# A change to a kernel

A Trainium2 kernel in raw Bass. Each change is traced through the code before it is run; then its result is given, and at the end why.

## The inputs

From the reference program:

~~~python
kernel_name = 'mk_vit_tower_cls_d1_tok_img1024_r4_9eadd8'
~~~

The reference program's inputs, by name, type and shape:

~~~text
x: float32 [8, 256, 256, 1]
cls_tok: float32 [1, 1, 256]
L0_tok_Wa: float32 [1024, 1]
L0_tok_ba: float32 [1]
L0_tok_Wd1: float32 [3072, 3]
L0_tok_bd1: float32 [3]
L0_tok_Wd2: float32 [12288, 3]
L0_tok_bd2: float32 [3]
L0_tok_Wd3: float32 [49152, 3]
L0_tok_bd3: float32 [3]
L0_attn_W_qkv: float32 [4, 256, 3072]
L0_attn_W_r: float32 [4, 256, 1024]
L0_attn_W_o: float32 [4, 1024, 256]
L0_attn_u: float32 [16, 64]
L0_attn_v: float32 [16, 64]
L0_attn_ln1_g: float32 [4, 256]
L0_attn_ln1_b: float32 [4, 256]
L0_attn_W_ff1: float32 [4, 256, 1024]
L0_attn_b_ff1: float32 [4, 1024]
L0_attn_W_ff2: float32 [4, 1024, 256]
L0_attn_b_ff2: float32 [4, 256]
L0_attn_ln2_g: float32 [4, 256]
L0_attn_ln2_b: float32 [4, 256]
L0_ffn_macro_w: float32 [256, 4]
L0_ffn_micro_w: float32 [4, 256, 2]
L0_ffn_gate_w: float32 [8, 256, 512]
L0_ffn_up_w: float32 [8, 256, 512]
L0_ffn_down_w: float32 [8, 512, 256]
~~~

## The kernel

This version passes the check below. Parts that the changes do not touch are left out, as marked.

~~~python
from contextlib import ExitStack
import numpy as np
import concourse.bass as bass
from concourse import mybir
F32 = mybir.dt.float32
F16 = mybir.dt.float16
I32 = mybir.dt.int32
ALU = mybir.AluOpType
ACT = mybir.ActivationFunctionType
AX = mybir.AxisListType
P = 128
B = 8
IMG = 256
D = IMG
KC = D // P
S = IMG + 1
CLS = IMG
L, H, DH, DF = 4, 16, 64, 1024
HD = H * DH
NP = HD // P
QT = 2
FC = DF // P
EPS = 1e-5
WS = 16.0
NT = B * QT + 1
E_N, E_F, E_G, E_K = 8, 512, 4, 2
# ... lines 27 to 30 left out
C_QKV, C_R, C_1, C_O, C_2 = 0, 6144, 8192, 10240, 12288
# ... lines 32 to 34 left out
G1, B1, G2, B2, BF2, BF1 = 0, 2, 4, 6, 8, 10
PAR_COLS = 18
BF1W = PAR_COLS
PAR_ALL = BF1W + FC
# ... lines 39 to 63 left out
def token_stage(nc, io, keep):
    NS = 3
    with ExitStack() as ctx:
# ... lines 67 to 74 left out
        bias = sb("gate_bias", [P, 10])
        scale = sb("gate_scale", [P, 10])
# ... lines 77 to 100 left out
        bank = [ctx.enter_context(nc.psum_tensor(f"ta{i}", [P, 512], F32)) for i in range(8)]
        ident, W, u16, wm, rT2, kr16, sel, res_w, par_all, par, cc = (keep[k] for k in (
            "ident", "w", "u16", "wm", "rT2", "kr16", "sel", "res_w", "par_all", "par", "cc"))
# ... lines 104 to 121 left out
        def _(sp):
# ... lines 123 to 126 left out
            sp.dma_start(bias[:, :], io["gate_bias"].partition_broadcast(P)).then_inc(wd_in, 16)
            sp.dma_start(ident[:, :], io["c_ident"]).then_inc(small_in, 16)
            sp.dma_start(cls_row[:, :], io["cls_tok"].partition_broadcast(B)).then_inc(small_in, 16)
            for dst, src in ((uv[:, :, :], io["uv"]), (hmask[:, :, :], io["c_hmask"]), (r_f[:, :, :], io["c_rT"]),
                             (sel[:, :, :], io["c_sel"]), (par_all[:, :, 0:PAR_COLS], io["par"]),
# ... lines 132 to 148 left out
        def _(pool):
# ... lines 150 to 155 left out
            for a, b_, v in ((0, 1, -0.125), (1, 4, 0.125), (4, 7, 0.25), (7, 10, 0.5)):
                pool.memset(scale[:, a:b_], v).then_inc(const_ok, 1)
# ... lines 158 to 160 left out
            step(pool.tensor_scalar(u16[:, :], uv[:, 0, :], WS, None, ALU.mult))
            step(pool.tensor_tensor(uv[:, 1, :], uv[:, 1, :], uv[:, 0, :], ALU.subtract))
            step(pool.tensor_scalar(uv[:, 1, :], uv[:, 1, :], WS, None, ALU.mult))
            step(pool.tensor_tensor(wm[:, :, :], hmask[:, :, :], uv[:, 1, :].unsqueeze(2).broadcast_to([P, NP, 32]), ALU.mult))
            step(pool.tensor_scalar(rT2[:, 0, :, :], r_f[:, :, :], 1.0, None, ALU.mult))
            step(pool.tensor_tensor(rT2[:, 1, :, :], r_f[:, :, :], rT2[:, 0, :, :], ALU.subtract))
            step(pool.tensor_scalar(res_w[:, 0, :], ident[:, :], WS, -WS / D, ALU.mult, ALU.add))
            step(pool.memset(res_w[:, 1, :], -WS / D))
            for i in range(BY_POOL):
                t, c = wst[:, i % NS, :], slice(i * 2048, (i + 1) * 2048)
                pool.wait_ge(w_hi, i + 1)
                pool.tensor_tensor(W[:, 1, c], t, W[:, 0, c], ALU.subtract).then_inc(w_lo, 1)
        @block.scalar
        def _(act):
# ... lines 175 to 181 left out
            def weights_hi(i):
# ... lines 183 to 186 left out
                if i < BY_POOL:
                    act.activation(t, t, ACT.Copy, scale=WS).then_inc(w_scaled, 1)
                    act.wait_ge(w_scaled, i + 1)
                    act.activation(hi, t, ACT.Copy).then_inc(w_hi, 1)
                else:
                    act.activation(hi, t, ACT.Copy, scale=WS).then_inc(w_hi, 1)
# ... lines 193 to 213 left out
            act.activation(rstd[:, 1, :], rstd[:, 0, :], ACT.Exp, scale=-0.5).then_inc(y0_ok, 1)
# ... lines 215 to 222 left out
        def _(v):
# ... lines 224 to 235 left out
            def split_weights(i):
# ... lines 237 to 240 left out
                v.scalar_tensor_tensor(W[:, 1, c], wst[:, i % NS, :], WS, W[:, 0, c],
                                       ALU.mult, ALU.subtract).then_inc(w_lo_v, 1)
            v.wait_ge(img_in, 16)
            src = img[:, :, :, :]
            for lv in range(3):
# ... lines 246 to 248 left out
                step(v.tensor_tensor(hi, src[:, :, :, 0:2 * c:2], src[:, :, :, 1:2 * c:2], ALU.subtract))
                d = det[lv][:, :, :, :].rearrange("p b k (r c) -> p b k r c", c=c)
                for out, x, op in ((app[lv][:, :, :, :], lo, ALU.add), (d[:, :, 0], lo, ALU.subtract),
                                   (d[:, :, 1], hi, ALU.add), (d[:, :, 2], hi, ALU.subtract)):
# ... lines 253 to 270 left out
            step(v.tensor_tensor(z[:, :, :], bank[0][:, 0:B * 10].rearrange("p (b m) -> p b m", m=10), bc(scale[:, :], 10), ALU.mult))
            step(v.tensor_scalar(bias[:, 0:1], bias[:, 0:1], -1.0, None, ALU.mult))
            step(v.tensor_tensor(z[:, :, :], z[:, :, :], bc(bias[:, :], 10), ALU.add))
            z3 = z[:, :, 1:10].rearrange("p b (l k) -> p b l k", k=3)
            step(v.tensor_reduce(top[:, :, :], z3, AX.X, ALU.max))
            v.tensor_tensor(z3, z3, top[:, :, :].unsqueeze(3).broadcast_to([P, B, 3, 3]), ALU.subtract).then_inc(logit_ok, 1)
# ... lines 277 to 295 left out
            for lv in (2, 1, 0):
# ... lines 297 to 300 left out
                for out, x, y in ((lo, a, d[:, :, 0]), (hi, d[:, :, 1], d[:, :, 2])):
                    step(v.tensor_tensor(out[:, :, 0:r:2, :], x, y, ALU.add), False)
                    step(v.tensor_tensor(out[:, :, 1:r:2, :], x, y, ALU.subtract), False)
# ... lines 304 to 306 left out
                step(v.tensor_tensor(dst[:, :, :, 1:2 * c:2], lo, hi, ALU.subtract))
# ... lines 308 to 313 left out
            step(v.tensor_scalar(par_all[:, :, BF1W:BF1W + FC], par_all[:, :, BF1:BF1 + FC], WS, None, ALU.mult))
            step(v.tensor_copy(par[:, :], par_all[:, 0, :]))
# ... lines 316 to 320 left out
            for b in range(B + 1):
# ... lines 322 to 327 left out
                v.tensor_tensor(dst, src, hi, ALU.subtract).then_inc(lo_ok, 1)
# ... lines 329 to 332 left out
        def _(pe):
# ... lines 334 to 338 left out
            for j in range(NP):
                if j >= 2:
                    pe.wait_ge(kr_ok, j - 1)
                for i, (k, a, m) in enumerate((k, a, m) for k in range(KC) for a, m in ((0, 0), (0, 1), (1, 0))):
                    c = C_R + k * HD + j * P
# ... lines 344 to 367 left out
def layer_norm_rows(v, step, x, out, stats, mv, rstd, var_ok, y0_ok):
# ... lines 369 to 381 left out
    for t in range(NT):
        step(v.tensor_scalar(out[0:rows(t), t, :], x[0:rows(t), t, :], mv[0:rows(t), t, 0:1], rstd[0:rows(t), 1, t:t + 1],
                             ALU.subtract, ALU.mult), t == NT - 1)
# ... lines 385 to 402 left out
VBD_COPY = H * HD + H * DH
VBD_IMAGE = 3 * VBD_COPY
def vbd_rows(vbd, b, j):
    return vbd[b, :].rearrange("(c n) -> c n", c=3)[:, 4 * j * HD:4 * (j + 1) * HD].rearrange("c (i n) -> c i n", i=4)
def vbd_diagonal(vbd, copy):
    first = copy * VBD_COPY
    return vbd[:, first:first + H * (HD + DH)].rearrange("b (h n) -> b h n", h=H)[:, :, 0:DH]
class Kind:
    def __init__(self, first, last, last_layer, opening, final):
        self.first, self.last, self.last_layer = first, last, last_layer
        self.ln2 = not opening
        self.next = not final
# ... lines 415 to 417 left out
MIDDLE = Kind(False, False, False, False, False)
# ... lines 419 to 427 left out
ORDER = tuple(range(C_R // SPLIT, C_1 // SPLIT)) + tuple(range(C_R // SPLIT)) + tuple(range(C_1 // SPLIT, PLAIN))
def kind_of(g):
# ... lines 430 to 434 left out
    return CLOSING if b == B - 1 else MIDDLE
def chunk_plan(b, kind):
    if kind.first:
        return (("we", None, E_CHUNKS, False),)
    if kind is MIDDLE:
        return (("w", PLAIN + (b - 1) * 2, 2, True), ("w", (b - 1) * 6, 6, False))
    if kind is CLOSING:
        return (("w", PLAIN + 12, 2, True), ("w", 36, 4, False), ("w", PLAIN + 14, 2, True))
    if kind is TAIL:
        return (("we", L * E_CHUNKS + (b - 1) * 8, 8, False),)
    return ()
# ... lines 446 to 449 left out
def attention_stage(nc, io, keep):
    with ExitStack() as ctx:
        sb = lambda n, s, d=F32: ctx.enter_context(nc.sbuf_tensor(n, s, d))
        sem = lambda n: ctx.enter_context(nc.semaphore(n))
        W, ident, hcls, u16, wm, rT2, kr16, sel, res_w, par_all, par, cc = (keep[k] for k in (
            "w", "ident", "hcls", "u16", "wm", "rT2", "kr16", "sel", "res_w", "par_all", "par", "cc"))
# ... lines 456 to 466 left out
        vs = sb("vs", [P, 2, QT, HD], F16)
        vbd = sb("vbd", [P, HD], F16)
# ... lines 469 to 479 left out
        hid = pt[:, 0:4, :, :, :].rearrange("p h t k s -> p (h t k s)").rearrange("p (t f s) -> p t f s", t=2, f=FC)
# ... lines 481 to 484 left out
        vcl = o2[0:B, :, :, :].rearrange("b t c s -> b (t c s)")[:, 0:2 * HD].rearrange("b (t n) -> b t n", t=2)
        x = sb("x", [P, KC, S])
        sq = sb("sq", [P, KC, S])
        y = sb("y", [P, S])
        t1 = sb("t1", [P, S])
        rel = sb("rel", [P, 2, S])
# ... lines 491 to 494 left out
        bank = [ctx.enter_context(nc.psum_tensor(f"bk{i}", [P, 512], F32)) for i in range(8)]
# ... lines 496 to 501 left out
        w_sem = {n: sem(n) for n in ("w_qk_in", "w_v_in", "w_r_in", "w_o_in", "w_1_in", "w_2_in")}
        vcls_done, kr_done, cc_done, proj_done, v_done = map(sem, ("vcls_done", "kr_done", "cc_done", "proj_done", "v_done"))
# ... lines 504 to 506 left out
        vcls_hi, kr_ok, q_ok, v_hi, ecol_ok = map(sem, ("vcls_hi", "kr_ok", "q_ok", "v_hi", "ecol_ok"))
        e_ok, ec_ok, p_hi, pc_hi, key_hi, rb_ok, o_hi = map(sem, ("e_ok", "ec_ok", "p_hi", "pc_hi", "key_hi", "rb_ok", "o_hi"))
        sq1_ok, ln1_ok, y1_ok, z1_hi, relu_ok, ff1_hi = map(sem, ("sq1_ok", "ln1_ok", "y1_ok", "z1_hi", "relu_ok", "ff1_hi"))
        sq2_ok, ln2_ok, y2_ok, z2_hi = map(sem, ("sq2_ok", "ln2_ok", "y2_ok", "z2_hi"))
        cc_ok, vcls_lo, k_ok, v_lo = map(sem, ("cc_ok", "vcls_lo", "k_ok", "v_lo"))
        qbd_ok, sc_ok, s_ok, p_lo, pc_lo, rs_ok, key_lo, on_ok, o_lo = map(sem, (
            "qbd_ok", "sc_ok", "s_ok", "p_lo", "pc_lo", "rs_ok", "key_lo", "on_ok", "o_lo"))
        par_ok, x1_ok, sum1_ok, newton1, z1_ok, z1_lo, rel_ok, ff1_lo = map(sem, (
            "par_ok", "x1_ok", "sum1_ok", "newton1", "z1_ok", "z1_lo", "rel_ok", "ff1_lo"))
        x2_ok, sum2_ok, vy_ok, sum_ok, mean_ok = map(sem, ("x2_ok", "sum2_ok", "vy_ok", "chunk_sum_ok", "chunk_mean_ok"))
        proj_hi, proj_lo, newton2, scaled2, z2_ok, z2_lo, hcls_ok = map(sem, (
            "proj_hi", "proj_lo", "newton2", "scaled2", "z2_ok", "z2_lo", "hcls_ok"))
        split_in = [sem("split_in0"), sem("split_in1")]
        split_out = [sem("split_out0"), sem("split_out1")]
        scaled, split_hi, split_lo = map(sem, ("scaled", "split_hi", "split_lo"))
        CONST = 6
        SCORE = 1.0 / (DH ** 0.5 * WS * WS)
        block = ctx.enter_context(nc.Block())
        TERMS = ((0, 0), (0, 1), (1, 0))
        OB = (7, 0, 2)
        RB = (1, 6)
        VB = (6, 7, 0, 1)
        FB = (2, 6, 7)
        wcol = lambda t, base, k, n, m: W[:, t, base + k * n + m * P:base + k * n + (m + 1) * P]
        chunk_at = lambda s: s // 2 + NP * (s % 2)
        def slots(h, kind):
# ... lines 533 to 542 stand in the diff
            sp.dma_start(flat(hin), io["hd"][0]).then_inc(hin_in, 16)
            sp.dma_start(lo_row[:, :], io["c_lo_row"]).then_inc(lo_row_in, 16)
            sp.wait_ge(const_ok, CONST)
            for b in range(B):
                sp.dma_start(io["vbd"][b, :].rearrange("(p n) -> p n", p=3 * (H + 1)), vbd[0:3 * (H + 1), :]).then_inc(zero_out, 16)
            sp.wait_ge(zero_out, 16 * B)
            count = sp.alloc_register("sp_count")
            def hold(signal, n):
                if not isinstance(n, int):
                    sp.reg_mov(count, n)
                    n = count
                sp.wait_ge(const_ok, CONST)
                sp.wait_ge(signal, n)
            def store_vcls(atl):
                hold(vcls_lo, atl(2, 2))
                for copy, t in enumerate((0, 0, 1)):
                    sp.dma_start(vbd_diagonal(io["vbd"], copy), vcl[:, t, :].rearrange("b (h d) -> b h d", h=H)).then_inc(vbd_out, 16)
                hold(vbd_out, atl(48, 48))
            def stack(at, part):
                hold(proj_lo, at(16, 8 * part + 8))
                if not isinstance(at.g, int) or at.g:
                    hold(s_done, at(32, 16 * part - 16))
                c0 = NP // 2 * part
                for a in range(2):
                    rows = slice(64 * a, 64 * a + 64)
                    for dst, src, lo in ((qs, rq, (0, 1)), (kh, rk, (0, 0)), (kl, rk, (1, 1))):
                        for half in range(2):
                            sp.dma_start(dst[64 * half:64 * half + 64, 2 * c0 + a:2 * c0 + NP:2, :],
                                         src[rows, lo[half], c0:c0 + NP // 2, :]).then_inc(stack_in, 16)
            def chunk_list(l, b, kind):
                out = []
                for name, base, n, _ in chunk_plan(b, kind):
                    for i in range(n):
                        if name == "we":
                            j = (l * E_CHUNKS if base is None else base) + i
                            out.append((io["we"][j], io["we_split"][j]))
                        else:
                            j = base + i if base + i >= PLAIN else ORDER[base + i]
                            out.append((io["w"][l + 1, j], io["w_split"][l + 1, :, :, bass.ds(j * SPLIT, SPLIT)]))
                return out
            def load_w(name, a, b, layer):
                sp.dma_start(W[:, :, a:b], io["w_split"][layer, :, :, a:b]).then_inc(w_sem[name], 16)
            def load_vbd(g):
                hold(o_done, 8 * g)
                for j in range(4):
# ... lines 588 to 593 stand in the diff
                sp.dma_start(flat(hres), io["hd"][g % B]).then_inc(hres_in, 16)
            def body(at, l, b, kind):
                n0 = chunks_before(at, l, kind)
                at1 = At(sp, at.g + 1)
                plan = chunk_list(l, b, kind)
                after = kind_of(at.g + 1) if kind.next else None
                def load_chunk(c):
                    hold(split_lo, n0 * 2 + (c - 1) if c >= 2 else n0 * 2)
                    sp.dma_start(wf[:, c % 2, :], plan[c][0]).then_inc(split_in[c % 2], 16)
                def store_chunk(c):
                    hold(split_lo, n0 * 2 + (c + 1))
                    sp.dma_start(plan[c][1], wh[:, c % 2, :, :]).then_inc(split_out[c % 2], 16)
                    if c + 2 < len(plan):
                        load_chunk(c + 2)
                if kind is CLOSING:
                    for k in range(KC):
                        c = C_QKV + k * 3 * HD + 2 * HD
                        load_w("w_v_in", c, c + HD, l + 1)
                for c in range(2 if plan else 0):
                    load_chunk(c)
                if kind.entry:
                    load_w("w_o_in", C_O, C_2, l)
                    load_w("w_1_in", C_1, C_O, l)
                    hold(ff2_done, at(2, 0))
                    load_w("w_2_in", C_2, W_COLS, l)
                if kind is MIDDLE and b == B - 2:
                    for i in range(2):
                        hold(split_out[i], n0 * 16)
                    load_w("w_r_in", C_R, C_1, l + 1)
                if kind.next and not kind.closing:
                    stack(at1, 0)
                if kind.ln2:
                    store(at, (B if kind.entry else b) - 1)
                if kind.closing:
                    stack(at1, 0)
# ... lines 629 to 640 stand in the diff
                if kind.next:
                    if not after.entry:
# ... lines 643 to 648 stand in the diff
                    load_hres(at.g + 1)
                if kind is CLOSING or (kind is MIDDLE and b == B - 2):
                    for i in range(2):
                        hold(split_out[i], (n0 + len(plan) // 2) * 16)
            def store(at, b):
                hold(z2_lo, at(2, 0))
                hold(hd_out, at(16, -16))
                sp.dma_start(io["hd"][b], flat(hout)).then_inc(hd_out, 16)
            store_vcls(At(sp, 0))
            for part in range(2):
                stack(At(sp, 0), part)
            load_vbd(0)
            load_hres(0)
            load_hin(0)
            iterations(sp, body)
            store(At(sp, L * B), B - 1)
            sp.wait_ge(hd_out, 16 * L * B)
# ... lines 666 to 668 left out
        def _(pool):
# ... lines 670 to 676 left out
            def split_projection(at, s):
                j = chunk_at(s)
                dst = rq if j < NP else rk
                n = at.put(count, 8, s // 2 + 1)
                pool.wait_ge(const_ok, CONST)
                pool.wait_ge(q_ok if j < NP else k_ok, n)
                pool.tensor_scalar(dst[:, 0, j % NP, :], rel[:, s % 2, :], 1.0, 1.0, ALU.mult, ALU.mult).then_inc(proj_hi, 1)
                pool.wait_ge(proj_hi, at(16, s + 1))
                pool.tensor_tensor(dst[:, 1, j % NP, :], rel[:, s % 2, :], dst[:, 0, j % NP, :], ALU.subtract).then_inc(proj_lo, 1)
# ... lines 686 to 694 left out
            def ln2_normalise(at):
                for k in range(KC):
                    pool.wait_ge(newton2, at(3, 0))
                    pool.tensor_tensor(x[:, k, :], x[:, k, :], y[:, :], ALU.mult).then_inc(scaled2, 1)
            def ln2_gain(at):
                for k in range(KC):
                    n = at.put(count, 2, k - 1)
                    pool.wait_ge(const_ok, CONST)
                    pool.wait_ge(scaled2, n)
                    pool.tensor_scalar(x[:, k, :], x[:, k, :], par[:, G2 + k:G2 + k + 1], par[:, B2 + k:B2 + k + 1],
                                       ALU.mult, ALU.add).then_inc(z2_ok, 1)
            def ln2_lo(at, b):
                for k in range(KC):
                    pool.wait_ge(z2_hi, at(2, k - 1))
                    pool.tensor_tensor(hout[:, 1, k, :], x[:, k, :], hout[:, 0, k, :], ALU.subtract).then_inc(z2_lo, 1)
                n = at.put(count, 2, 0)
# ... lines 711 to 721 stand in the diff
                            centred_before += 1
                            m = at.put(count2, 2, centred_before - 2)
                        pool.wait_ge(const_ok, CONST)
                        pool.wait_ge(split_in[i], count)
                        if centred:
                            pool.wait_ge(mean_ok, m)
                            pool.tensor_scalar(wf[:, i, :], wf[:, i, :], WS, row_mean[:, i:i + 1], ALU.mult, ALU.add).then_inc(scaled, 1)
                        else:
                            pool.tensor_scalar(wf[:, i, :], wf[:, i, :], WS, 1.0, ALU.mult, ALU.mult).then_inc(scaled, 1)
                        pool.reg_mov(count, n0 * 2 + (c + 1))
                        pool.reg_mov(count2, n0 * 16 + 16 * (c // 2))
                        pool.wait_ge(const_ok, CONST)
                        pool.wait_ge(scaled, count)
                        pool.wait_ge(split_out[i], count2)
                        pool.tensor_scalar(wh[:, i, 0, :], wf[:, i, :], 1.0, 1.0, ALU.mult, ALU.mult).then_inc(split_hi, 1)
                        pool.wait_ge(split_hi, n0 * 2 + (c + 1))
                        pool.tensor_tensor(wh[:, i, 1, :], wf[:, i, :], wh[:, i, 0, :], ALU.subtract).then_inc(split_lo, 1)
                        c += 1
            for s in range(2 * NP):
                split_projection(At(pool, 0), s)
            def body(at, l, b, kind):
                at1 = At(pool, at.g + 1)
                for h in range(H):
                    for s in slots(h, kind):
                        split_projection(at1, s)
                    if h == 3 and kind.ln2:
                        ln2_newton(at)
                    if h == 4 and kind.ln2:
                        ln2_normalise(at)
                    if h == 5 and kind.ln2:
# ... lines 752 to 759 stand in the diff
            ln2_gain(At(pool, L * B))
            ln2_lo(At(pool, L * B), B - 1)
        @block.tensor
        def _(pe):
            mm = pe.matmul
            count = pe.alloc_register("pe_count")
            def project(at, s):
                if s >= 2 or not isinstance(at.g, int) or at.g:
                    pe.wait_ge(q_ok if s % 2 == 0 else k_ok, at(8, s // 2))
                for i, (k, (a, m)) in enumerate((k, t) for k in range(KC) for t in TERMS):
                    r = mm(bank[4 + s % 2][:, 0:S], wcol(a, C_QKV, k, 3 * HD, chunk_at(s)), hin[:, m, k, :], start=i == 0, stop=i == 5)
                r.then_inc(proj_done, 1)
            def project_r(atl, j):
                if j >= 2:
                    pe.wait_ge(kr_ok, atl(8, j - 1))
                for i, (k, (a, m)) in enumerate((k, t) for k in range(KC) for t in TERMS):
                    r = mm(bank[4 + j % 2][:, 0:S], wcol(a, C_R, k, HD, j), rT2[:, m, k, :], start=i == 0, stop=i == 5)
                r.then_inc(kr_done, 1)
            def project_v(at, u):
                tt, half = divmod(u, 2)
                c0 = C_QKV + 2 * HD + half * 512
                for i, (k, (a, m)) in enumerate((k, t) for k in range(KC) for t in TERMS):
                    r = mm(bank[VB[u]][:, :], hin[:, m, k, tt * P:(tt + 1) * P],
                           W[:, a, c0 + k * 3 * HD:c0 + k * 3 * HD + 512], start=i == 0, stop=i == 5)
                r.then_inc(v_done, 1)
            def class_v():
                for half in range(2):
                    c0 = C_QKV + 2 * HD + half * 512
                    for i, (k, (a, m)) in enumerate((k, t) for k in range(KC) for t in TERMS):
                        r = mm(bank[6 + half][0:B, :], hcls[:, m, k, :], W[:, a, c0 + k * 3 * HD:c0 + k * 3 * HD + 512],
# ... lines 790 to 822 left out
            for s in range(2 * NP):
                project(first, s)
# ... lines 825 to 827 left out
            def body(at, l, b, kind):
                at1 = At(pe, at.g + 1)
# ... lines 830 to 840 left out
                for h in range(H):
# ... lines 842 to 854 left out
                    if 0 in slots(h, kind):
                        pe.wait_ge(hin_in, at(16, 32))
                        if kind.closing:
                            pe.wait_ge(kr_ok, atl(8, 8))
                            pe.wait_ge(w_sem["w_qk_in"], atl1(32, 0))
                    for s in slots(h, kind):
                        project(at1, s)
# ... lines 862 to 911 left out
                if kind.entry:
                    pe.wait_ge(w_sem["w_o_in"], atl(16, 0))
                for m_ in range(KC):
                    for i, k in ((i, k) for i in range(2) for k in range(KC)):
                        mm(bank[4 + m_][:, 0:S], res_w[:, int(k != m_), :], hres[:, i, k, :], start=i + k == 0, stop=False)
                    for c in range(NP):
                        if m_ == 0:
                            pe.wait_ge(o_lo, at(8, c + 1))
                        for i, (a, m) in enumerate(TERMS):
                            r = mm(bank[4 + m_][:, 0:S], wcol(a, C_O, c, D, m_), o2[:, m, c, :], start=False, stop=(c == NP - 1 and i == 2))
                    r.then_inc(wo_done, 1)
                if kind.closing:
                    pe.wait_ge(w_sem["w_v_in"], atl1(32, 0))
                if kind.next:
                    project_v(at1, 0)
                variance(sum1_ok, at(1, 1), 3, var1_done)
# ... lines 928 to 933 stand in the diff
                for j in range(FC):
                    if kind.next and 1 <= j <= 2:
                        pe.wait_ge(v_lo, at1(4, j))
                    if j >= 3:
                        pe.wait_ge(ff1_hi, at(8, j - 2))
                        if j % 2:
                            pe.wait_ge(rel_ok, at(4, (j - 3) // 2 + 1))
                    for i, (k, (a, m)) in enumerate((k, t) for k in range(KC) for t in TERMS):
                        r = mm(bank[FB[j % 3]][:, 0:S], wcol(a, C_1, k, DF, j), hmid[:, m, k, :], start=i == 0, stop=i == 5)
# ... lines 943 to 948 stand in the diff
                            pe.wait_ge(ff1_lo, at(8, c + 1))
                        for i, (a, m) in enumerate(TERMS):
                            r = mm(bank[4 + m_][:, 0:S], wcol(a, C_2, c, D, m_), hid[:, m, c, :], start=c + i == 0, stop=(c == FC - 1 and i == 2))
                    r.then_inc(ff2_done, 1)
            iterations(pe, body)
            variance(sum2_ok, L * B, 7, var2_done)
        @block.scalar
        def _(act):
            def take_q(at, s):
                act.wait_ge(proj_done, at(16, s + 1))
                if s or not isinstance(at.g, int) or at.g:
                    act.wait_ge(proj_lo, at(16, s - 1))
                j = chunk_at(s)
                act.activation(rel[:, s % 2, :], bank[4 + s % 2][:, 0:S], ACT.Identity, bias=u16[:, j:j + 1]).then_inc(q_ok, 1)
            def v_part(at, u):
                act.wait_ge(v_done, at(4, u + 1))
# ... lines 965 to 970 left out
            def first_rstd(var_done, n, bk, log_ok, y_ok):
                act.wait_ge(var_done, n)
                act.activation(y[:, :], bank[bk][:, 0:S], ACT.Ln, bias=eps[:, 0:1]).then_inc(log_ok, 1)
                act.wait_ge(log_ok, n)
                act.activation(y[:, :], y[:, :], ACT.Exp, scale=-0.5).then_inc(y_ok, 1)
# ... lines 976 to 994 left out
            for s in range(0, 2 * NP, 2):
                take_q(first, s)
# ... lines 997 to 1004 left out
            def body(at, l, b, kind):
                at1, atl, atl1 = At(act, at.g + 1), At(act, l), At(act, l + 1)
                act.wait_ge(sc_ok, at(1, 1))
                act.activation(ec[:, :], ec[:, :], ACT.Exp, bias=nbc[:, 0:1], scale=-1.0, accum_out=sumc[:, 0:1]).then_inc(ec_ok, 1)
                for h in range(H):
                    for qt in range(QT):
                        act.wait_ge(s_ok, at(32, 2 * h + qt + 1))
                        act.activation(E[:, h % 2, qt, :], E[:, h % 2, qt, :], ACT.Exp, bias=nb[:, 2 * h + qt:2 * h + qt + 1],
                                       scale=-1.0, accum_out=sums[:, qt, h:h + 1]).then_inc(e_ok, 1)
                    for s in slots(h, kind):
                        if s % 2 == 0:
                            take_q(at1, s)
# ... lines 1017 to 1037 left out
                for c in range(NP):
                    act.wait_ge(rb_done, at(8, c + 1))
                    if c >= 2:
                        act.wait_ge(on_ok, at(8, c - 1))
                    act.activation(sq[:, c % 2, :], bank[RB[c % 2]][:, 0:S], ACT.Copy, scale=1.0 / WS).then_inc(rb_ok, 1)
                    if c:
                        o_part(at, c - 1)
                o_part(at, NP - 1)
                for m in range(KC):
                    act.wait_ge(wo_done, at(2, m + 1))
                    act.activation(sq[:, m, :], bank[4 + m][:, 0:S], ACT.Square, scale=1.0 / WS).then_inc(sq1_ok, 1)
                if kind.next:
                    v_part(at1, 0)
                first_rstd(var1_done, at(1, 1), 3, ln1_ok, y1_ok)
                if kind.next:
                    v_part(at1, 1)
                for k in range(KC):
# ... lines 1055 to 1070 stand in the diff
            iterations(act, body)
            first_rstd(var2_done, L * B, 7, ln2_ok, y2_ok)
            ln2_hi(At(act, L * B))
        @block.vector
        def _(v):
            count = v.alloc_register("dve_count")
            def take_k(at, s):
                j = chunk_at(s)
                v.wait_ge(proj_done, at(16, s + 1))
                v.wait_ge(proj_lo, at(16, s - 1))
                v.tensor_tensor(rel[:, s % 2, :], bank[4 + s % 2][:, 0:S], kr16[:, j - NP, :], ALU.add).then_inc(k_ok, 1)
            def v_part(at, u):
                v.wait_ge(v_hi, at(4, u + 1))
                tt, half = divmod(u, 2)
                c = slice(half * 512, half * 512 + 512)
                v.tensor_tensor(vs[:, 1, tt, c], bank[VB[u]][:, :], vs[:, 0, tt, c], ALU.subtract).then_inc(v_lo, 1)
            def class_v(atl):
                for half in range(2):
                    v.wait_ge(vcls_hi, atl(2, half + 1))
                    c = slice(half * 512, half * 512 + 512)
                    v.tensor_tensor(vcl[:, 1, c], bank[6 + half][0:B, :], vcl[:, 0, c], ALU.subtract).then_inc(vcls_lo, 1)
            def class_q(at):
                v.wait_ge(proj_lo, at(16, 16))
# ... lines 1094 to 1105 left out
            def sum_squares(ready, n, done):
                v.wait_ge(ready, n)
                v.tensor_tensor(t1[:, :], sq[:, 0, :], sq[:, 1, :], ALU.add).then_inc(done, 1)
# ... lines 1109 to 1114 left out
            for s in range(1, 2 * NP, 2):
                take_k(first, s)
# ... lines 1117 to 1119 left out
            def p_part(at, h):
                v.wait_ge(p_hi, at(16, h + 1))
                v.tensor_tensor(pt[:, h, 1, :, 0:IMG], bank[2 + h % 2][:, :].rearrange("p (k s) -> p k s", k=QT),
                                pt[:, h, 0, :, 0:IMG], ALU.subtract).then_inc(p_lo, 1)
# ... lines 1124 to 1126 left out
            def o_part(at, c):
                v.wait_ge(o_hi, at(8, c + 1))
                v.tensor_tensor(o2[:, 1, c, :], x[:, c % 2, :], o2[:, 0, c, :], ALU.subtract).then_inc(o_lo, 1)
            def chunk_mean(at, l, kind, c, k):
# ... lines 1131 to 1135 left out
                v.tensor_scalar(row_mean[:, i:i + 1], row_mean[:, i:i + 1], -WS / SPLIT, None, ALU.mult).then_inc(mean_ok, 1)
            def body(at, l, b, kind):
                at1, atl, atl1 = At(v, at.g + 1), At(v, l), At(v, l + 1)
# ... lines 1139 to 1144 left out
                for h in range(H):
# ... lines 1146 to 1156 left out
                    for s in slots(h, kind):
                        if s % 2:
                            take_k(at1, s)
# ... lines 1160 to 1163 left out
                    if h == 3:
                        v.wait_ge(pc_hi, at(1, 1))
                        v.tensor_tensor(by_quad(pt[:, :, 1, :, CLS]), class_rows(bank[6][:, 0:QT * P].rearrange("p (k w) -> p k w", k=QT)),
                                        by_quad(pt[:, :, 0, :, CLS]), ALU.subtract).then_inc(pc_lo, 1)
# ... lines 1168 to 1189 left out
                if kind is MIDDLE or kind is CLOSING:
                    chunk_mean(at, l, kind, 0, 0)
                    chunk_mean(at, l, kind, 1, 1)
                for c in range(NP):
# ... lines 1194 to 1197 left out
                    v.tensor_tensor(x[:, c % 2, :], bank[OB[c % 3]][:, 0:S], sq[:, c % 2, :], ALU.mult).then_inc(on_ok, 1)
# ... lines 1199 to 1201 left out
                if kind.entry:
                    v.wait_ge(z2_lo, at(2, 0))
                    v.tensor_copy(par[:, :], par_all[:, l, :]).then_inc(par_ok, 1)
                    v.wait_ge(par_ok, atl(1, 0))
                v.wait_ge(o_lo, at(8, 8))
                for m in range(KC):
                    if m == KC - 1:
                        sum_squares(sq1_ok, at(2, 2), sum1_ok)
                    v.wait_ge(sq1_ok, at(2, m + 1))
                    v.tensor_scalar(x[:, m, :], bank[4 + m][:, 0:S], 1.0 / WS, None, ALU.mult).then_inc(x1_ok, 1)
                if kind.next:
                    v_part(at1, 0)
                variance_y(y1_ok, at(1, 1), 3, newton1)
                v.wait_ge(newton1, at(3, 1))
                v.scalar_tensor_tensor(t1[:, :], t1[:, :], -0.5, y[:, :], ALU.mult, ALU.mult).then_inc(newton1, 1)
                v.wait_ge(newton1, at(3, 2))
                v.scalar_tensor_tensor(y[:, :], t1[:, :], 1.5, y[:, :], ALU.add, ALU.mult).then_inc(newton1, 1)
                v.wait_ge(newton1, at(3, 3))
                v.wait_ge(x1_ok, at(2, 2))
                for k in range(KC):
                    v.scalar_tensor_tensor(x[:, k, :], x[:, k, :], par[:, G1 + k:G1 + k + 1], y[:, :], ALU.mult, ALU.mult).then_inc(z1_ok, 1)
                for k in range(KC):
                    v.wait_ge(z1_hi, at(2, k + 1))
                    v.scalar_tensor_tensor(hmid[:, 1, k, :], x[:, k, :], par[:, B1 + k:B1 + k + 1], hmid[:, 0, k, :],
# ... lines 1226 to 1231 stand in the diff
                def hidden_lo(j):
# ... lines 1233 to 1247 stand in the diff
                hidden_lo(FC - 1)
                if kind.next:
                    v_part(at1, 2)
                    v_part(at1, 3)
                    class_q(at1)
                v.wait_ge(z1_lo, at(2, 2))
                for m in range(KC):
                    if m == KC - 1:
                        sum_squares(sq2_ok, at(2, 2), sum2_ok)
                    v.wait_ge(sq2_ok, at(2, m + 1))
                    v.tensor_scalar(x[:, m, :], bank[4 + m][:, 0:S], 1.0 / WS, par[:, BF2 + m:BF2 + m + 1], ALU.mult, ALU.add).then_inc(x2_ok, 1)
            iterations(v, body)
            variance_y(y2_ok, L * B, 7, vy_ok)
def expert_stage(nc, io, keep):
    with ExitStack() as ctx:
        sb = lambda n, s, d=F32: ctx.enter_context(nc.sbuf_tensor(n, s, d))
        sem = lambda n: ctx.enter_context(nc.semaphore(n))
# ... lines 1265 to 1307 left out
        hid = sb("hidden", [P, E_K, 2, E_F], F16)
        bank = [ctx.enter_context(nc.psum_tensor(f"ex{i}", [P, 512], F32)) for i in range(8)]
# ... lines 1310 to 1339 left out
        def _(sp):
# ... lines 1341 to 1352 left out
            def hold(signal, n):
                if not isinstance(n, int):
                    sp.reg_mov(count, n)
                    n = count
                sp.wait_ge(zero_ok, ZEROS)
                sp.wait_ge(signal, n)
            def load(j, parity):
                sp.dma_start(xs[:, parity, :], io["xs"][bass.ds(j * P, P), :]).then_inc(xs_in[parity], 16)
            def tile(at, parity, last):
                if not isinstance(at.g, int):
                    hold(x_done, at(1, 1))
                    hold(h_ok[1], at(1, 1))
                    load(at(1, 2), parity)
                hold(y_ok, at(1, 1))
# ... lines 1367 to 1378 left out
        def _(pool):
# ... lines 1380 to 1396 left out
        def _(act):
# ... lines 1398 to 1401 left out
            act.activation(rstd[:, 1, :], rstd[:, 0, :], ACT.Exp, scale=-0.5).then_inc(y0_ok, 1)
# ... lines 1403 to 1409 left out
            act.activation(s_[:, 0:NT - 1, :], bank[1][:, 0:(NT - 1) * n].rearrange("p (t n) -> p t n", n=n), ACT.Exp, scale=-1.0 / WS).then_inc(rexp_ok, 1)
            act.activation(s_[0:B, NT - 1, :], bank[1][0:B, (NT - 1) * n:NT * n], ACT.Exp, scale=-1.0 / WS).then_inc(rexp_ok, 1)
# ... lines 1412 to 1415 left out
            def silu(at, k):
                act.wait_ge(gu_done[k], at(1, 1))
                act.wait_ge(h_ok[k], at(1, 0))
                act.activation(gs[:, k, :], bank[2 * k][:, :], ACT.Silu, scale=1.0 / WS).then_inc(silu_ok[k], 1)
            def hidden_hi(at, k):
                act.wait_ge(t_done[k], at(1, 1))
                act.activation(hid[:, k, 0, :], bank[4 + k][:, :], ACT.Copy).then_inc(hid_hi[k], 1)
# ... lines 1423 to 1435 left out
        def _(v):
# ... lines 1437 to 1444 left out
            step(v.tensor_scalar(rw[:, :, :], rw[:, :, :], WS, None, ALU.mult))
            step(v.tensor_copy(rw2[:, 0, :, :], rw[:, :, :]))
            step(v.tensor_tensor(rw2[:, 1, :, :], rw[:, :, :], rw2[:, 0, :, :], ALU.subtract))
# ... lines 1448 to 1461 left out
            for b in range(B + 1):
                v.wait_ge(xt_hi, b + 1)
                src, dst = images(b)
                v.tensor_tensor(dst(1), src, dst(0), ALU.subtract).then_inc(xt_lo, 1)
# ... lines 1466 to 1472 left out
            for i in range(E_G):
                step(v.tensor_tensor(eq[:, :, i:i + 1], eq[:, :, i:i + 1], rem[:, :, :], ALU.mult))
                step(v.tensor_tensor(rem[:, :, :], rem[:, :, :], eq[:, :, i:i + 1], ALU.subtract))
# ... lines 1476 to 1494 left out
            step(v.tensor_tensor(base[:, :], end[:, :], tiles_n[:, :], ALU.subtract))
            step(v.tensor_scalar(base[:, :], base[:, :], float(P), None, ALU.mult))
            step(v.tensor_tensor(place[:, :, :], tg(2), upto_n, ALU.add))
            step(v.tensor_tensor(place[:, :, :], place[:, :, :], total[:, :, :], ALU.subtract))
# ... lines 1499 to 1520 left out
            def rows_lo(at, parity):
                v.wait_ge(x_hi, at(1, 1))
                v.tensor_tensor(xt[:, parity, 1, :, :].rearrange("p k s -> p (k s)"), bank[7][:, 0:D],
                                xt[:, parity, 0, :, :].rearrange("p k s -> p (k s)"), ALU.subtract).then_inc(x_lo, 1)
# ... lines 1525 to 1529 left out
            def hidden_lo(at, k):
                v.wait_ge(hid_hi[k], at(1, 1))
                v.tensor_tensor(hid[:, k, 1, :], bank[4 + k][:, :], hid[:, k, 0, :], ALU.subtract).then_inc(hid_lo[k], 1)
            def tile(at, parity, last):
# ... lines 1534 to 1546 left out
                v.tensor_scalar(ys[:, parity, :], bank[6][:, 0:D], 1.0 / (WS * WS), None, ALU.mult).then_inc(y_ok, 1)
# ... lines 1548 to 1556 left out
        def _(pe):
# ... lines 1558 to 1615 left out
            def down(at, k, g):
# ... lines 1617 to 1619 left out
                for i, (f, (a, m)) in enumerate((f, t) for f in range(EFC) for t in TERMS):
                    w = we[:, bass.ds(g * E_K + k, 1), DOWN + f, a, :].rearrange("p e c -> p (e c)")
                    r = mm(bank[6][:, 0:D], hid[:, k, m, f * P:(f + 1) * P], w, start=k + i == 0, stop=(k == E_K - 1 and i == EFC * 3 - 1))
                if k == E_K - 1:
                    r.then_inc(down_done, 1)
            def tile(at, parity, last):
# ... lines 1626 to 1629 left out
                if not last:
                    at1 = At(pe, at.g + 1)
                    gate_up(at1, 1 - parity, 0, pe.snap(of_tile[1 - parity], min_val=0, max_val=E_G - 1))
# ... lines 1633 to 1649 left out
def clear(nc, semaphores):
    with nc.Block() as block:
        @block.gpsimd
        def _(pool):
            for s in semaphores:
                pool.sem_clear(s)
def vit_tower(nc, io):
# ... lines 1657 to 1660 left out
    io["cc"] = nc.dram_tensor("cc_dram", [H * S], F32, kind="Internal").ap()
# ... lines 1662 to 1666 left out
    with ExitStack() as ctx:
        sb = lambda n, s, d=F32: ctx.enter_context(nc.sbuf_tensor(n, s, d))
        keep = {"ident": sb("ident", [P, P])}
        with ExitStack() as inner:
            keep["w"] = inner.enter_context(nc.sbuf_tensor("w_sb", [P, 2, W_COLS], F16))
# ... lines 1672 to 1681 left out
            held("par", [P, PAR_ALL])
# ... lines 1683 to 1685 left out
def laid_out(i):
# ... lines 1687 to 1692 left out
    a = {
# ... lines 1694 to 1700 left out
        "par": np.concatenate([by_col(g("L0_attn_" + n)) for n in ("ln1_g", "ln1_b", "ln2_g", "ln2_b", "b_ff2", "b_ff1")], axis=2).transpose(1, 0, 2),
        "b2": g("L0_attn_b_ff2").reshape(-1),
        "uv": np.stack([g("L0_attn_" + n).reshape(NP, P).T for n in ("u", "v")], axis=1),
# ... lines 1704 to 1718 left out
~~~

## The check

Each version is built for the chip and then run in the instruction-level simulator with its race detector on. The run must end, and the outputs must be finite and agree with the reference within bounds. A version can fail by a data race, a semaphore race, a deadlock, NaN or inf, wrong values, a read of memory that it has not written, or a refusal by the build. The simulator fills memory that was never written with NaN and refuses most reads of bytes that still belong to an earlier tile.

## Change 1, to the kernel above

~~~diff
--- before.py
+++ after.py
@@ -533,10 +533,11 @@
             if not kind.next:
                 return ()
             if not kind.closing:
-                return (h,)
-            return tuple(i - NP for i in range((3 * h + 1) // 2, (3 * h + 4) // 2) if i >= NP)
+                return (h,) if h < LATE[0] else ()
+            return tuple(i - NP for i in range((3 * h + 1) // 2, (3 * h + 4) // 2) if NP <= i < NP + LATE[0])
         def position_slots(h, kind):
             return tuple(i for i in range((3 * h + 1) // 2, (3 * h + 4) // 2) if i < NP) if kind.closing else ()
+        LATE = (2 * NP - 2, 2 * NP - 1)
         flat = lambda t: t[:, :, :, :].rearrange("p t k s -> p (t k s)")
         @block.sync
         def _(sp):
@@ -588,6 +589,7 @@
                     sp.dma_start(vbd[32 * j:32 * j + 12, :], vbd_rows(io["vbd"], g % B, j)).then_inc(vbd_in, 16)
             def load_hin(g):
                 hold(v_done, 4 * g + 4)
+                hold(proj_done, 16 * g + 16)
                 sp.dma_start(flat(hin), io["hd"][(g + 1) % B]).then_inc(hin_in, 16)
             def load_hres(g):
                 hold(ff1_done, 8 * g)
@@ -629,12 +631,6 @@
                 if kind.entry:
                     store_vcls(At(sp, l))
                     load_vbd(at.g)
-                if kind.next:
-                    stack(at1, 1)
-                if kind is MIDDLE and b == B - 2:
-                    for k in range(KC):
-                        c = C_QKV + k * 3 * HD
-                        load_w("w_qk_in", c, c + 2 * HD, l + 1)
                 late = max(len(plan) - 3, 0)
                 for c in range(late):
                     store_chunk(c)
@@ -643,6 +639,11 @@
                         load_vbd(at.g + 1)
                     if after.next:
                         load_hin(at.g + 1)
+                    stack(at1, 1)
+                if kind is MIDDLE and b == B - 2:
+                    for k in range(KC):
+                        c = C_QKV + k * 3 * HD
+                        load_w("w_qk_in", c, c + 2 * HD, l + 1)
                 for c in range(late, len(plan)):
                     store_chunk(c)
                 if kind.next:
@@ -711,11 +712,14 @@
                 pool.wait_ge(const_ok, CONST)
                 pool.wait_ge(z2_lo, n)
                 pool.tensor_copy(hcls[:, :, :, b], hout[:, :, :, CLS]).then_inc(hcls_ok, 1)
-            def split_chunks(at, l, b, kind):
+            def split_chunks(at, l, b, kind, late_splits):
                 n0 = chunks_before(at, l, kind)
                 c = centred_before = 0
+                late = max(sum(n for _, _, n, _ in chunk_plan(b, kind)) - 3, 0)
                 for _, _, n, centred in chunk_plan(b, kind):
                     for _ in range(n):
+                        if c == late:
+                            late_splits()
                         i = c % 2
                         pool.reg_mov(count, n0 * 16 + 16 * (c // 2 + 1))
                         if centred:
@@ -752,8 +756,12 @@
                         ln2_gain(at)
                     if h == 9 and kind.ln2:
                         ln2_lo(at, (B if kind.entry else b) - 1)
-                if chunk_plan(b, kind):
-                    split_chunks(at, l, b, kind)
+                if kind.next:
+                    late_splits = lambda: [split_projection(at1, s) for s in LATE]
+                    if chunk_plan(b, kind):
+                        split_chunks(at, l, b, kind, late_splits)
+                    else:
+                        late_splits()
             iterations(pool, body)
             ln2_newton(At(pool, L * B))
             ln2_normalise(At(pool, L * B))
@@ -928,6 +936,10 @@
                 if kind.next:
                     for u in range(1, 4):
                         project_v(at1, u)
+                    pe.wait_ge(sq1_ok, at(2, 2))
+                    pe.wait_ge(x1_ok, at(2, 2))
+                    for s in LATE:
+                        project(at1, s)
                 pe.wait_ge(z1_lo, at(2, 2))
                 if kind.entry:
                     pe.wait_ge(w_sem["w_1_in"], atl(16, 0))
@@ -943,6 +955,9 @@
                     r.then_inc(ff1_done, 1)
                 if kind.entry:
                     pe.wait_ge(w_sem["w_2_in"], atl(16, 0))
+                if kind.next:
+                    pe.wait_ge(q_ok, at1(8, 8))
+                    pe.wait_ge(k_ok, at1(8, 8))
                 for m_ in range(KC):
                     for c in range(FC):
                         if m_ == 0:
@@ -1055,16 +1070,17 @@
                     act.wait_ge(z1_ok, at(2, k + 1))
                     act.activation(hmid[:, 0, k, :], x[:, k, :], ACT.Identity, bias=par[:, B1 + k:B1 + k + 1]).then_inc(z1_hi, 1)
                 if kind.next:
-                    act.wait_ge(proj_lo, at1(16, 16))
+                    take_q(at1, LATE[0])
                 for j in range(FC):
                     act.wait_ge(ff1_done, at(8, j + 1))
                     if j % 2:
                         act.wait_ge(ff1_lo, at(8, j - 1))
-                        act.activation(rel[:, 1, :], bank[FB[j % 3]][:, 0:S], ACT.Relu, bias=par[:, BF1 + j:BF1 + j + 1], scale=1.0 / WS).then_inc(relu_ok, 1)
+                        act.activation(sq[:, 1, :], bank[FB[j % 3]][:, 0:S], ACT.Relu, bias=par[:, BF1 + j:BF1 + j + 1], scale=1.0 / WS).then_inc(relu_ok, 1)
                     act.activation(hid[:, 0, j, :], bank[FB[j % 3]][:, 0:S], ACT.Relu, bias=par[:, BF1 + j:BF1 + j + 1], scale=1.0 / WS).then_inc(ff1_hi, 1)
                 if kind.next:
                     v_part(at1, 2)
                     v_part(at1, 3)
+                act.wait_ge(ff1_lo, at(8, 8))
                 for m in range(KC):
                     act.wait_ge(ff2_done, at(2, m + 1))
                     act.activation(sq[:, m, :], bank[4 + m][:, 0:S], ACT.Square, bias=par[:, BF2 + m:BF2 + m + 1], scale=1.0 / WS).then_inc(sq2_ok, 1)
@@ -1226,6 +1242,7 @@
                                            ALU.add, ALU.subtract).then_inc(z1_lo, 1)
                 if kind.next:
                     v_part(at1, 1)
+                    take_k(at1, LATE[1])
                 if kind is CLOSING:
                     chunk_mean(at, l, kind, 6, 2)
                     chunk_mean(at, l, kind, 7, 3)
@@ -1233,15 +1250,15 @@
                     v.wait_ge(ff1_hi, at(8, j + 1))
                     if j % 2:
                         v.wait_ge(relu_ok, at(4, j // 2 + 1))
-                        v.tensor_tensor(hid[:, 1, j, :], rel[:, 1, :], hid[:, 0, j, :], ALU.subtract).then_inc(ff1_lo, 1)
+                        v.tensor_tensor(hid[:, 1, j, :], sq[:, 1, :], hid[:, 0, j, :], ALU.subtract).then_inc(ff1_lo, 1)
                     else:
                         v.wait_ge(rel_ok, at(4, j // 2 + 1))
-                        v.scalar_tensor_tensor(hid[:, 1, j, :], rel[:, 0, :], 1.0 / WS, hid[:, 0, j, :],
+                        v.scalar_tensor_tensor(hid[:, 1, j, :], sq[:, 0, :], 1.0 / WS, hid[:, 0, j, :],
                                                ALU.mult, ALU.subtract).then_inc(ff1_lo, 1)
                 for j in range(0, FC, 2):
                     v.wait_ge(ff1_hi, at(8, j + 1))
                     v.wait_ge(ff1_lo, at(8, max(j - 1, 0)))
-                    v.tensor_scalar(rel[:, 0, :], bank[FB[j % 3]][:, 0:S], par[:, BF1W + j:BF1W + j + 1], 0.0, ALU.add, ALU.max).then_inc(rel_ok, 1)
+                    v.tensor_scalar(sq[:, 0, :], bank[FB[j % 3]][:, 0:S], par[:, BF1W + j:BF1W + j + 1], 0.0, ALU.add, ALU.max).then_inc(rel_ok, 1)
                     if j:
                         hidden_lo(j - 1)
                     hidden_lo(j)
~~~

### Trace

1. Hunks in order.
- `slots`: slots 14 and 15 leave the head loops; `LATE = (14, 15)`.
- SP `load_hin`: extra hold on `proj_done`.
- SP body: `stack(at1, 1)` and the `w_qk_in` loads move behind `load_hin`.
- Pool `split_chunks`: takes `late_splits`, called at chunk index `late`; the whole call sits under `if kind.next`.
- PE: `project` for 14 and 15 into banks 4 and 5 after `project_v`, behind `sq1_ok` and `x1_ok`; `q_ok`/`k_ok` waits before the second feed-forward product.
- ACT: the wait on `proj_lo` is replaced by `take_q`; relu scratch is `sq[:, 1]`; new wait on `ff1_lo`.
- DVE: `take_k` for slot 15; scratch becomes `sq[:, 0]`.

2. Slot coverage. Non-closing gives h = 0..13. Closing gives h=5: range(8,9) → slot 0; h=10: range(15,17) → 7, 8; h=14: range(21,23) keeps 21 → 13, drops 22; h=15: range(23,24) drops 23. LATE adds 14 and 15, so each iteration with `kind.next` makes 16 `proj_done`, 8 `q_ok` and 8 `k_ok`. `LATE` is bound before any call of `slots`. The counts remain whole.

3. Are banks 4 and 5 free at the late projections? They hold the output of `C_O`. ACT Square reads them and counts `sq1_ok`; DVE `tensor_scalar` reads them and counts `x1_ok`. PE waits for both at `at(2, 2)`. `project(at1, 14)` also waits `q_ok` at 7, and slot 15 `k_ok` at 7, both from slots 12 and 13. Afterwards the `C_2` product rewrites the banks only after `q_ok` and `k_ok` reach 8, increments attached to the reads of `take_q` and `take_k`. A PSUM collision, which the Trainium skill's PSUM page describes per bank and quadrant, is excluded there.

4. Could the `C_O` product now overrun slot 12 or 13? Its first write precedes the printed `o_lo` wait. PE lines 862 to 911 are left out. ACT and DVE execute `take_q`/`take_k` before their `rb_ok`/`on_ok` work in program order, while any explicit PE wait in those lines is unseen. A wait there for eight `q_ok` or `k_ok` would block, but no printed line shows one.

5. `rel` handoff. `take_q(14)` writes `rel[:, 0]` after `proj_lo` 13, meaning slot 12 was split. `take_k(15)` writes `rel[:, 1]` after `proj_lo` 14. Pool reads after `q_ok` 8 or `k_ok` 8. Next iteration slot 0 waits `at(16, -1)`, which is slot 14's split; slot 1 waits `at(16, 0)`. The removed ACT wait on `proj_lo` 16 guarded only the former reuse of `rel[:, 1]`, which no longer happens.

6. Scratch in `sq`, shape [P, 2, S] in F32, the same row shape as `rel`. Previous readers are `sum_squares(sq1_ok, ...)` on DVE. ACT writes `sq[:, 1]` at j=1 after `ff1_done` 2, which PE counts after `z1_lo` 2, which DVE counts after `sum1_ok` through the variance and `newton1` chain. DVE's own write of `sq[:, 0]` follows the same chain. At j=3 ACT waits `ff1_lo` 2, counted by `hidden_lo(1)`; at j=7 it waits 6. DVE at j=2 waits `ff1_lo` 1, and at j=6 waits 5, covering `hidden_lo(4)`.

7. End of that window: the final Square writes `sq[:, 0]` and `sq[:, 1]`. ACT first waits `ff1_lo` at 8, so `hidden_lo(7)` and the last even read have ended. DVE then reads only after `sq2_ok`. No overwritten scratch remains.

8. `hin` reuse. `load_hin(g+1)` overwrites images used by late projections. The hold is 16(g+1)+16 on `proj_done`: at g=0, 32, equal to prologue 16 plus this body's 16. `load_hin(0)` needs 16, supplied by the prologue. The `v_done` hold remains.

9. Does SP lock against pool? MIDDLE has 8 chunks, so late = 5 on both sides. SP stores 0..4 and thereby loads up to 6. Pool finishes 0..4, then does slots 14 and 15, then chunk 5. SP waits in `load_hin` and `stack(at1, 1)` for PE and `proj_lo` 16; pool reaches those without chunk 7. SP then stores 5, loading 7. An empty plan takes the else branch; a short plan gives late 0, which is still met once.

10. CLOSING adds a DVE dependence: `chunk_mean` 7 waits for a load that `store_chunk(5)` starts after `stack(at1, 1)`. That stack needs `k_ok` 8; `take_k(at1, LATE[1])` stands before `chunk_mean` 6 and 7 on DVE. It also needs `q_ok` 8; ACT reaches `take_q` after `z1_hi`, whose inputs DVE produced earlier. PE's late projections wait for `sq1_ok` and `x1_ok`, and for `q_ok` and `k_ok` at 7, from slots 12 and 13. Chunk 5 is not centred, so pool can complete it. The possible cycle is broken by that placement.

11. Register use: after `late_splits`, `pool.reg_mov(count, n0 * 16 + ...)` loads `count`; `count2` is set later. The lambda is called within its own body, so `at1` is the right one. For a final kind with no `next`, the chunk call is skipped: `chunk_plan` names only first, MIDDLE, CLOSING and TAIL. TAIL's place as a non-final kind is in left-out lines, though image 0's `first` and the separate `final` flag agree with it.

12. `w_qk_in` at b = 6. The load overwrites the q,k weights used by slots 14 and 15 for image 7; `stack(at1, 1)` has held `proj_lo` 16 before it. With ORDER, R takes 8 chunks and the q,k,v range 24; by the end of b = 5, 30 are stored, covering q,k chunks 0..7 and 12..19. The earlier `hold(split_out[i], n0 * 16)` confirms their arrival. PE in CLOSING waits `w_qk_in` at the layer's 32.

13. Late stack against next writes. `stack(at1, 1)` reads columns 4..7 of `rq`/`rk`. Pool rewrites them from slot 8, at head 8 or at head 10 in closing. The `stack_in` wait of PE is left out, but heads from 8 consume that part and must follow it. DVE `class_q(at1)` waits `proj_lo` 16 and stands after the hidden loop, reachable since pool depends on no later DVE work for late splits except means already issued.

14. Weighing: nothing printed yields a fault. The riskiest access is the late write of banks 4 and 5, closed before it by `sq1_ok`/`x1_ok` and after it by `q_ok`/`k_ok` at 8. The residual risk is a wait in PE's left-out lines. The forecast is a pass.

Verdict before the run: it passes the check (chance of passing: 83 in 100).

### Result

The version passed the check. It also gave the right result on a Trainium2 chip.

## Why change 1 passed

A near version failed with a data race:

~~~text
RaceCondition: Single-core race (core 0)
WRITE(w_sb) without proper synchronization with prior op READ(w_sb) which is PE instruction #3655, but this WRITE is only synchronized with PE instructions through #3645. The current op is SDMA packets on HWDGE queue of SP (qSPDynamicHW) engines 0,1,2,3,4,5,6,7,8,9,10,11,12,13,14,15 (#376 on engine 0).
Prior Instruction I-15114 :  PE Matmult out=[dt.float32@bk4_set:[[512, 128], [1, 257]]] in=[dt.float16@hin_set+514:[[1028, 128], [1, 257]], dt.float16@w_sb_set+640:[[28672, 128], [1, 128]]] start_tensor_calc=False stop_tensor_calc=False tile_size=(128, 128) tile_position=(0, 0) 
[cut]
~~~

From that version to this one:

~~~diff
--- before.py
+++ after.py
@@ -632,8 +632,4 @@
                     store_vcls(At(sp, l))
                     load_vbd(at.g)
-                if kind is MIDDLE and b == B - 2:
-                    for k in range(KC):
-                        c = C_QKV + k * 3 * HD
-                        load_w("w_qk_in", c, c + 2 * HD, l + 1)
                 late = max(len(plan) - 3, 0)
                 for c in range(late):
@@ -645,4 +641,8 @@
                         load_hin(at.g + 1)
                     stack(at1, 1)
+                if kind is MIDDLE and b == B - 2:
+                    for k in range(KC):
+                        c = C_QKV + k * 3 * HD
+                        load_w("w_qk_in", c, c + 2 * HD, l + 1)
                 for c in range(late, len(plan)):
                     store_chunk(c)
~~~

The easiest place to break is the `w_qk_in` load in the MIDDLE body with `b == B - 2`. It overwrites the q and k columns of `W` for layer `l + 1`, while PE still projects image 7 with layer `l`. The late slots 14 and 15 read those columns too.

In this version the load follows `stack(at1, 1)`, which holds `proj_lo` at 16. Each `proj_lo` follows a `q_ok` or `k_ok`, and these follow `proj_done`. `load_hin(at.g + 1)` just before also holds `proj_done` for all 16 slots.

The near version differs only in issuing the load before both holds. The message names an SP DMA write of `w_sb` against a PE matmul into `bk4` reading `w_sb_set+640`. With C_QKV = 0 that is k = 0, chunk 5, hence slot 10. The earlier holds included `proj_lo` 8 and `s_done` in `stack(at1, 0)` and, in `store`, `z2_lo`. Pool issues `ln2_lo` at head 9 after splitting slot 9, so slot 10 is likely the first one uncovered.

The kernel before the change had `stack(at1, 1)` ahead of this load. The rule, that a DMA overwriting what PE reads needs synchronization covering its last reader, is shown by the message; the holds are in the code.

The trace in hindsight. Step 12 decided it: `stack(at1, 1)` "has held `proj_lo` 16 before it". Step 8 recounted the second gate, 32 at g = 0, correctly.

Step 5 is false where it says the removed wait "guarded only the former reuse of `rel[:, 1]`". That ACT wait also stood before the first `ff1_hi`, which DVE awaited before writing `rel[:, 0]`, so it guarded slot 14's data as well. Both reuses are now in `sq`, so the conclusion stands.

Step 4 left open a PE wait in left-out lines, and step 13 inferred the `stack_in` ordering with "must follow it". Step 12's chunk count uses the unprinted `SPLIT`. The simulator pass and the correct chip result show no failure from these in the runs made.

To carry over. When reads of a weight buffer are moved later, check that each DMA reloading that buffer is issued after a hold reached only once the last moved read has completed, counting slots at the body that changes layer.
